# A change to a kernel

A Trainium2 kernel in Tile for eight cores. Each change is traced through the code before it is run; then its result is given, and at the end why.

## The inputs

From the reference program:

~~~python
kernel_name = 'mk_prb_d1_jaxref_r8_732617'
~~~

The reference program's inputs, by name, type and shape, before any split over the cores:

~~~text
L0_attn_x: bfloat16 [4, 1024, 256]
L0_attn_w_qkv: bfloat16 [6144, 256]
L0_attn_w_out: bfloat16 [256, 2048]
L0_ffn_up_kernel: bfloat16 [256, 1024]
L0_ffn_up_bias: bfloat16 [1024]
L0_ffn_down_kernel: bfloat16 [1024, 256]
L0_ffn_down_bias: bfloat16 [256]
~~~

## The kernel

This version passes the check below.

~~~python
import math
import numpy as np
import concourse.bass as bass
import concourse.tile as tile
from concourse import mybir
from concourse.replica_groups import get_cc_xor_peer_info
BF = mybir.dt.bfloat16
F16 = mybir.dt.float16
F32 = mybir.dt.float32
I32 = mybir.dt.int32
U16 = mybir.dt.uint16
ACT = mybir.ActivationFunctionType
ALU = mybir.AluOpType
AX = mybir.AxisListType
S = 1024
D = 256
HD = 128
NH = 8
SCALE = 1.0 / math.sqrt(HD)
SHIFT = 16.0
ORDER = [(h, q) for h in range(5) for q in range(2)] + [(h, q) for q in range(2) for h in range(5, 8)]
def input_shard_spec():
    b = ("core_a", "core_b")
    return {
        "L0_attn_x": (b, None, None),
        "L0_attn_w_out": (None, "hbm"),
        "L0_ffn_up_kernel": (None, "hbm"),
        "L0_ffn_up_bias": ("hbm",),
        "L0_ffn_down_kernel": ("hbm", None),
    }
def _tables():
    inv = 1.0 / 10000.0 ** (np.arange(0, HD, 2, dtype=np.float64) / HD)
    pos = np.arange(S).reshape(128, 8).T.reshape(-1)
    f = np.outer(inv, pos.astype(np.float64))
    cos = np.concatenate([np.cos(f), np.cos(f)], 0)
    sin = np.concatenate([np.sin(f), -np.sin(f)], 0)
    return [a.astype(np.float16) for a in (np.eye(128), cos, sin)]
def kernel(tc, ins, outs):
    nc = tc.nc
    out = outs[0]
    x, wqkv, wout = ins["L0_attn_x"], ins["L0_attn_w_qkv"], ins["L0_attn_w_out"]
    upk, upb = ins["L0_ffn_up_kernel"], ins["L0_ffn_up_bias"]
    dnk, dnb = ins["L0_ffn_down_kernel"], ins["L0_ffn_down_bias"]
    eyeh_d, cos_d, sin_d = [
        nc.inline_tensor(a, name=n) for a, n in zip(_tables(), ("eyeh_c", "cos_c", "sin_c"))
    ]
    from contextlib import ExitStack
    with ExitStack() as st:
        cst = st.enter_context(tc.sbuf_pool(name="cst", bufs=1))
        shr = st.enter_context(tc.sbuf_pool(name="shr", bufs=1))
        work = st.enter_context(tc.sbuf_pool(name="work", bufs=2))
        pps = st.enter_context(tc.sbuf_pool(name="pp", bufs=2))
        ps_s = st.enter_context(tc.psum_pool(name="ps_s", bufs=2))
        ps_o = st.enter_context(tc.psum_pool(name="ps_o", bufs=1))
        ps_m = st.enter_context(tc.psum_pool(name="ps_m", bufs=2))
        V, A, P, G = nc.vector, nc.scalar, nc.tensor, nc.gpsimd
        A.preload_act_table_set("natural_log_exp_and_others")
        x_sb = cst.tile([128, 8, D], BF, name="x_sb")
        xr = x[0].rearrange("(p t) d -> p t d", p=128)
        eyeh = cst.tile([128, 128], F16, name="eyeh")
        cos = cst.tile([128, S], F16, name="cos")
        sin = cst.tile([128, S], F16, name="sin")
        wT = cst.tile([128, 2, 24 * 128], BF, name="wT")
        woT = cst.tile([128, NH, D], BF, name="woT")
        nc.sync.dma_start(out=x_sb[:, 0:4], in_=xr[:, 0:4])
        nc.sync.dma_start(out=x_sb[:, 4:8], in_=xr[:, 4:8])
        nc.scalar.dma_start(out=eyeh[:], in_=eyeh_d[:])
        nc.scalar.dma_start(out=sin[:], in_=sin_d[:])
        nc.scalar.dma_start(out=cos[:], in_=cos_d[:])
        pid = nc.sync.partition_id()
        half = pid % 2
        def load_w(g, a, b):
            nc.sync.dma_start_transpose(
                out=wT[:, :, (g * 8 + a) * 128 : (g * 8 + b) * 128],
                in_=wqkv[bass.ds(half * 1024 + g * 2048 + a * 128, (b - a) * 128), :],
            )
        load_w(1, 0, 1)
        load_w(0, 0, 1)
        load_w(2, 0, 4)
        load_w(1, 1, 4)
        load_w(0, 1, 4)
        load_w(2, 4, 8)
        load_w(1, 4, 8)
        load_w(0, 4, 8)
        nc.sync.dma_start_transpose(out=woT[:], in_=wout[:, :])
        ff = cst.tile([128, 2048], BF, name="ff")
        nc.sync.dma_start(
            out=ff[:, 0:1024].rearrange("p (t n) -> p t n", t=2),
            in_=upk[:, :].rearrange("(t p) n -> p t n", p=128),
        )
        nc.sync.dma_start(
            out=ff[:, 1024:2048].rearrange("p (t n) -> p t n", t=4),
            in_=dnk[:, :].rearrange("(t p) n -> p t n", p=128),
        )
        ub_b = cst.tile([128, 4], BF, name="ub_b")
        with nc.allow_non_contiguous_dma("bias"):
            nc.sync.dma_start(out=ub_b[:], in_=upb[:].rearrange("(t p) -> p t", p=128))
        db_b = cst.tile([128, D], BF, name="db_b")
        nc.sync.dma_start(out=db_b[:], in_=dnb[:].partition_broadcast(128))
        ub = cst.tile([128, 4], F32, name="ub")
        db_h = cst.tile([128, D], F32, name="db_h")
        shift = cst.tile([128, 1], F32, name="shift")
        nc.gpsimd.memset(shift[:], -SHIFT)
        eps = cst.tile([128, 1], F32, name="eps")
        nc.gpsimd.memset(eps[:], 1e-5)
        st.enter_context(
            tc.manual_schedule(
                engines={
                    mybir.EngineType.PE,
                    mybir.EngineType.Activation,
                    mybir.EngineType.DVE,
                    mybir.EngineType.Pool,
                }
            )
        )
        st6 = cst.tile([128, 8, 6], F32, name="st6")
        mv = cst.tile([128, 8, 2], F32, name="mv")
        lnv = cst.tile([128, 8], F32, name="lnv")
        rstd = cst.tile([128, 8], F32, name="rstd")
        xn = cst.tile([128, 8, D], F16, name="xn")
        xnT = cst.tile([128, 2, S], F16, name="xnT")
        v_sb = cst.tile([128, 8, NH, 130], F16, name="v_sb")
        G.memset(v_sb[:, :, :, 128:129], 1.0)
        qk = cst.tile([128, 2 * NH, S], F16, name="qk")
        oT = cst.tile([128, NH, S], F16, name="oT")
        rcp = cst.tile([128, NH, 8], F32, name="rcp")
        hT = cst.tile([128, 4, S], BF, name="hT")
        yres = cst.tile([128, 8, D], F32, name="yres")
        ysend = cst.tile([128, 8, D], BF, name="ysend")
        fq = cst.tile([128, 2048], BF, name="fq")
        def ln_stats(t0, n):
            for t in range(t0, t0 + n):
                V.bn_stats(st6[:, t], x_sb[:, t])
        def ln_aggr(t0):
            for t in range(t0, t0 + 4):
                V.bn_aggr(mv[:, t], st6[:, t])
            ln_rstd(t0)
        def ln_rstd(t0):
            sl = slice(t0, t0 + 4)
            A.activation(lnv[:, sl], mv[:, sl, 1], ACT.Ln, bias=eps[:])
            A.activation(rstd[:, sl], lnv[:, sl], ACT.Exp, scale=-0.5)
        def ln_apply(t0):
            for t in range(t0, t0 + 4):
                V.tensor_scalar(
                    xn[:, t], x_sb[:, t], mv[:, t, 0:1], rstd[:, t : t + 1], ALU.subtract, ALU.mult
                )
        def xn_transpose(t0):
            pt = ps_m.tile([128, 2, 4, 128], F16, name="pt", tag="m")
            for t in range(4):
                for d in range(2):
                    P.transpose(pt[:, d, t], xn[:, t0 + t, d * 128 : (d + 1) * 128], eyeh[:])
            src = pt[:].rearrange("p d t c -> p d (t c)")
            dst = xnT[:, :, t0 * 128 : t0 * 128 + 512]
            A.activation(dst[:, 0], src[:, 0], ACT.Copy)
            V.tensor_copy(dst[:, 1], src[:, 1])
        def residual(t):
            V.scalar_tensor_tensor(yres[:, t], x_sb[:, t], 0.5, db_h[:], ALU.mult, ALU.add)
        def v_proj(g, t):
            pv = ps_m.tile([128, 512], F32, name="pv", tag="m")
            for d in range(2):
                P.matmul(
                    pv[:],
                    lhsT=xnT[:, d, t * 128 : (t + 1) * 128],
                    rhs=wT[:, d, 2048 + g * 512 : 2560 + g * 512],
                    start=d == 0,
                    stop=d == 1,
                )
            dst = v_sb[:, t, g * 4 : g * 4 + 4, 0:128]
            src = pv[:].rearrange("p (h e) -> p h e", h=4)
            if t % 2:
                V.tensor_copy(dst, src)
            else:
                A.activation(dst, src, ACT.Copy)
        raws = {}
        def qk_proj(o, n):
            if o not in raws:
                raws[o] = work.tile([128, S], F16, name="raw", tag="raw")
            pq = ps_m.tile([128, 512], F32, name="pq", tag="m")
            for d in range(2):
                P.matmul(
                    pq[:],
                    lhsT=wT[:, d, o * 128 : (o + 1) * 128],
                    rhs=xnT[:, d, n * 512 : (n + 1) * 512],
                    start=d == 0,
                    stop=d == 1,
                )
            A.activation(raws[o][:, n * 512 : (n + 1) * 512], pq[:], ACT.Copy)
        def rope(o, sl, ce, ae):
            raw = raws[o]
            w = sl.stop - sl.start
            rot = work.tile([128, S], F16, name="rot", tag="rot")
            cs = work.tile([128, S], F16, name="cs", tag="cs")
            V.tensor_tensor(rot[0:64, :w], raw[64:128, sl], sin[64:128, sl], ALU.mult)
            V.tensor_tensor(rot[64:128, :w], raw[0:64, sl], sin[0:64, sl], ALU.mult)
            ce.tensor_tensor(cs[:, :w], raw[:, sl], cos[:, sl], ALU.mult)
            ae.tensor_tensor(qk[:, o, sl], cs[:, :w], rot[:, :w], ALU.add)
        s_of, p_of, o_of = {}, {}, {}
        def unit(i):
            return ORDER[i // 4] + (i % 4,)
        def scores(i):
            scores_mm(i)
            scores_exp(i)
        def scores_mm(i):
            h, qb, p = unit(i)
            if p == 0:
                p_of[h, qb] = pps.tile([128, 8, 512], BF, name="pT", tag="pT")
            s = s_of[i] = ps_s.tile([128, 2, 512], F32, name="s", tag="s")
            for j in range(2):
                kt = 2 * p + j
                P.matmul(
                    s[:, j],
                    lhsT=qk[:, NH + h, kt * 128 : (kt + 1) * 128],
                    rhs=qk[:, h, qb * 512 : (qb + 1) * 512],
                    start=True,
                    stop=True,
                )
        def scores_exp(i):
            h, qb, p = unit(i)
            A.activation(
                p_of[h, qb][:, 2 * p : 2 * p + 2],
                s_of.pop(i)[:],
                ACT.Exp,
                bias=shift[:],
                scale=SCALE,
            )
        def values(i, kts=None):
            h, qb, p = unit(i)
            if p == 0:
                o_of[h, qb] = [
                    ps_o.tile([128, 512], F32, name=f"po{k}", tag=f"po{k}") for k in range(2)
                ]
            for k in range(2):
                values_half(h, qb, k, kts or (2 * p, 2 * p + 1))
                if p == 3:
                    normalize(h, qb, k)
        def values_half(h, qb, k, kts):
            po, pT = o_of[h, qb][k], p_of[h, qb]
            for kt in kts:
                for q in range(2):
                    qt = 2 * k + q
                    P.matmul(
                        po[:, q * 129 : q * 129 + 129],
                        lhsT=pT[:, kt, qt * 128 : (qt + 1) * 128],
                        rhs=v_sb[:, kt, h, 0:129],
                        start=(kt == 0 and q == 0),
                        stop=(kt == 7),
                        skip_group_check=True,
                    )
        on_of = {}
        def normalize(h, qb, k):
            pov = o_of[h, qb][k][:, 0:258].rearrange("p (q e) -> p q e", e=129)
            r = rcp[:, h, qb * 4 + 2 * k : qb * 4 + 2 * k + 2]
            V.reciprocal(r, pov[:, :, 128])
            if k == 0:
                on_of[h, qb] = work.tile([128, 4, 128], F16, name="on", tag="on")
            V.tensor_tensor(
                on_of[h, qb][:, 2 * k : 2 * k + 2],
                pov[:, :, 0:128],
                r.unsqueeze(2).to_broadcast([128, 2, 128]),
                ALU.mult,
            )
        def o_transpose(h, qb, qts=range(4), eng=None):
            if ORDER.index((h, qb)) < 9:
                nc.sync.dma_start_transpose(
                    out=oT[:, h, qb * 512 : (qb + 1) * 512].rearrange("p (a b) -> p a b", a=4),
                    in_=on_of[h, qb][:].rearrange("p a b -> p (a b)"),
                )
                return
            pt = ps_m.tile([128, 4, 128], F16, name="pt", tag="m")
            for qt in qts:
                P.transpose(pt[:, qt], on_of[h, qb][:, qt], eyeh[:])
            a, b = qts[0], qts[-1] + 1
            dst = oT[:, h, qb * 512 + a * 128 : qb * 512 + b * 128]
            src = pt[:, a:b].rearrange("p a b -> p (a b)")
            if eng is A:
                A.activation(dst, src, ACT.Copy)
            else:
                V.tensor_copy(dst, src)
        def quantize_ops():
            T = shr.tile([128, 64, 32], BF, name="qT", offset=0)
            X = shr.tile([128, 64, 32], BF, name="qX", offset=4096)
            B = shr.tile([128, 64, 32], BF, name="qA", offset=8192)
            N = shr.tile([128, 64, 32], BF, name="qN", offset=12288)
            L = shr.tile([128, 64, 32], BF, name="qL", offset=16384)
            am = cst.tile([128, 64], F32, name="am")
            sc = cst.tile([128, 64], F32, name="sc")
            rs = cst.tile([128, 64], F32, name="rs")
            u = lambda ap: ap.bitcast(U16)
            ops = []
            for c in range(4):
                b = slice(16 * c, 16 * c + 16)
                f = slice(512 * c, 512 * c + 512)
                t, x_, a, n, l = T[:, b], X[:, b], B[:, b], N[:, b], L[:, b]
                am_, sc_, rs_ = am[:, b], sc[:, b], rs[:, b]
                bc = lambda ap: ap.unsqueeze(2).to_broadcast([128, 16, 32])
                ops += [
                    lambda t=t, f=f: V.transpose(t.rearrange("p a b -> p (a b)"), ff[:, f]),
                    lambda t=t, am_=am_: V.tensor_reduce(
                        am_, t, AX.X, ALU.max, apply_absolute_value=True
                    ),
                    lambda am_=am_: V.tensor_scalar(am_, am_, 1e-30, None, ALU.max),
                    lambda am_=am_, sc_=sc_: V.tensor_scalar(
                        sc_.bitcast(I32), am_.bitcast(I32), 0x7F800000, None, ALU.bitwise_and
                    ),
                    lambda sc_=sc_: V.tensor_scalar(sc_, sc_, 0.25, None, ALU.mult),
                    lambda sc_=sc_, rs_=rs_: V.reciprocal(rs_, sc_),
                    lambda x_=x_, t=t, rs_=rs_: V.tensor_tensor(x_, t, bc(rs_), ALU.mult),
                    lambda x_=x_, a=a: V.tensor_scalar(u(a), u(x_), 0x7FFF, None, ALU.bitwise_and),
                    lambda n=n, a=a: V.tensor_scalar(u(n), u(a), 32.0, None, ALU.add),
                    lambda n=n: V.tensor_scalar(u(n), u(n), 0x7FC0, None, ALU.bitwise_and),
                    lambda n=n: V.tensor_scalar(n, n, 1.0, 6.0, ALU.max, ALU.min),
                    lambda l=l, a=a: V.tensor_scalar(l, a, 0.25, 0.5, ALU.is_ge, ALU.mult),
                    lambda a=a: V.tensor_scalar(a, a, 0.75, 0.5, ALU.is_ge, ALU.mult),
                    lambda l=l, a=a: V.tensor_tensor(l, l, a, ALU.add),
                    lambda n=n, l=l: V.scalar_tensor_tensor(n, n, -1.0, l, ALU.add, ALU.add),
                    lambda x_=x_: V.tensor_scalar(u(x_), u(x_), 0x8000, None, ALU.bitwise_and),
                    lambda n=n, x_=x_: V.tensor_tensor(u(n), u(n), u(x_), ALU.bitwise_or),
                    lambda t=t, n=n, sc_=sc_: V.tensor_tensor(t, n, bc(sc_), ALU.mult),
                    lambda t=t, f=f: V.transpose(fq[:, f], t.rearrange("p a b -> p (a b)")),
                ]
            return ops
        upq = fq[:, 0:1024].rearrange("p (t n) -> p t n", t=2)
        dnq = fq[:, 1024:2048].rearrange("p (t n) -> p t n", t=4)
        def ffn_up(f, n):
            ph = ps_m.tile([128, 512], F32, name="ph", tag="m")
            for d in range(2):
                P.matmul(
                    ph[:],
                    lhsT=upq[:, d, f * 128 : (f + 1) * 128],
                    rhs=xnT[:, d, n * 512 : (n + 1) * 512],
                    start=d == 0,
                    stop=d == 1,
                )
            A.activation(
                hT[:, f, n * 512 : (n + 1) * 512], ph[:], ACT.Gelu_apprx_tanh, bias=ub[:, f : f + 1]
            )
        def project(t, heads, ffn, dst):
            py = ps_m.tile([128, D], F32, name="py", tag="m")
            ts_ = slice(t * 128, (t + 1) * 128)
            mm = [(hT[:, f, ts_], dnq[:, f]) for f in range(4 if ffn else 0)]
            mm += [(oT[:, h, ts_], woT[:, h]) for h in heads]
            for k, (a, b) in enumerate(mm):
                P.matmul(py[:], lhsT=a, rhs=b, start=k == 0, stop=k == len(mm) - 1)
            V.tensor_tensor(dst[:, t], py[:], yres[:, t], ALU.add)
        def project_last(c):
            ts = (4 + 2 * c, 5 + 2 * c)
            py = ps_s.tile([128, 2, 512], F32, name="s", tag="s")[:, 0]
            for j, t in enumerate(ts):
                P.matmul(
                    py[:, j * D : (j + 1) * D],
                    lhsT=oT[:, 7, t * 128 : (t + 1) * 128],
                    rhs=woT[:, 7],
                    start=True,
                    stop=True,
                )
            sl = slice(ts[0], ts[1] + 1)
            V.tensor_tensor(
                ysend[:, sl], py.rearrange("p (a b) -> p a b", a=2), yres[:, sl], ALU.add
            )
        spans = [(0, 4), (4, 6), (6, 8)]
        pair, gath, off = [], [], 0
        for c, (t0, t1) in enumerate(spans):
            n = (t1 - t0) * D
            pair.append(shr.tile([128, n], BF, name=f"pair{c}", offset=off))
            gath.append(shr.tile([128, 4, n], BF, name=f"gath{c}", offset=off + 2 * n))
            off += 10 * n
        osum = cst.tile([128, 8, D], BF, name="osum")
        outv = out[:].rearrange("b (p t) d -> p b t d", p=128)
        groups = [list(range(8))]
        def route(arm, r, to):
            me = arm.logical - arm.logical % 8 + r
            return get_cc_xor_peer_info(me, r ^ to, node_id_4=arm.node_id_4)
        def arrivals(arm, senders, to):
            return sum(bin(route(arm, k, to).peer_dma_mask).count("1") for k in senders)
        def send(cc, arm, c, to, dst, src, sem):
            via = route(arm, arm.logical % 8, to)
            cc.remote_dma(
                dst,
                src,
                remote_sem=sem,
                pid=via.peer_pid,
                routing_id=via.peer_routing_id,
                dma_engine_mask=via.peer_dma_mask,
            )
        def flat(t, c):
            return t[:, spans[c][0] : spans[c][1]].rearrange("p a b -> p (a b)")
        def hop1(cc, chunks):
            for arm in tc.SwitchCoreId([mybir.EngineType.Pool], n=128):
                r = arm.logical % 8
                if r % 2:
                    for c in chunks:
                        send(cc, arm, c, r - 1, pair[c][:], flat(ysend, c), cc.sems[c])
                else:
                    cc.wait_entry_barrier(synchronizes=[])
                    for c in chunks:
                        cc.wait_inc(cc.sems[c], arrivals(arm, [r + 1], r), acquire=[pair[c][:]])
        def add_pair(c):
            V.tensor_tensor(flat(osum, c), flat(ysend, c), pair[c][:], ALU.add)
        def hop2(cc, chunks):
            for arm in tc.SwitchCoreId([mybir.EngineType.Pool], n=128):
                r = arm.logical % 8
                if r == 0:
                    for c in chunks:
                        n = arrivals(arm, (2, 4, 6), 0)
                        cc.wait_inc(cc.sems[3 + c], n, acquire=[gath[c][:]])
                elif r % 2 == 0:
                    for c in chunks:
                        send(cc, arm, c, 0, gath[c][:, r // 2], flat(osum, c), cc.sems[3 + c])
        def store(c):
            t0, t1 = spans[c]
            nc.scalar.dma_start(out=outv[:, 0, t0:t1], in_=osum[:, t0:t1])
            nc.sync.dma_start(
                out=outv[:, 1:4, t0:t1],
                in_=gath[c][:, 1:4].rearrange("p b (t d) -> p b t d", d=D),
            )
        ln_stats(0, 4)
        ln_aggr(0)
        ln_stats(4, 2)
        ln_apply(0)
        ln_stats(6, 2)
        xn_transpose(0)
        ln_aggr(4)
        qk_proj(NH, 0)
        qk_proj(0, 0)
        ln_apply(4)
        rope(NH, slice(0, 512), V, V)
        xn_transpose(4)
        rope(0, slice(0, 512), G, V)
        qk_proj(NH, 1)
        rope(NH, slice(512, 1024), V, V)
        v_proj(0, 0)
        v_proj(0, 1)
        scores(0)
        scores(1)
        qk_proj(0, 1)
        rope(0, slice(512, 1024), V, V)
        v_proj(0, 2)
        v_proj(0, 3)
        fill = {i: [] for i in range(64)}
        late = {i: [] for i in range(64)}
        fill[1] += [lambda: v_proj(0, 4), lambda: v_proj(0, 5)]
        fill[2] += [lambda: v_proj(0, 6), lambda: v_proj(0, 7)]
        for h, s0 in ((1, 0), (2, 6), (3, 14), (4, 22), (5, 26), (6, 30), (7, 34)):
            for k, o in enumerate((NH + h, h)):
                for n in range(2):
                    fill[s0 + 2 * k + n] += [lambda o=o, n=n: qk_proj(o, n)]
                late[s0 + 2 * k + 1] += [
                    lambda o=o, e=V if h == 1 else G: rope(o, slice(0, S), e, e)
                ]
        for t, i in enumerate((10, 11, 12, 13, 18, 19, 20, 21)):
            fill[i] += [lambda t=t: v_proj(1, t)]
        for u in range(15):
            h, qb = ORDER[u]
            fill[4 * u + 5] += [lambda h=h, qb=qb: o_transpose(h, qb)]
        for t in range(8):
            late[39 + t // 2] += [lambda t=t: residual(t)]
        qops = quantize_ops()
        i = 4
        while qops:
            for _ in range(3 if i % 4 == 0 else 2):
                if qops:
                    late[i] += [qops.pop(0)]
            i += 1
        for t, i in ((4, 48), (5, 56), (6, 59), (7, 60)):
            fill[i] += [lambda t=t: project(t, [], True, yres)]
        for t in range(4):
            fill[(52, 53, 54, 54)[t] + 1] += [lambda t=t: project(t, range(NH), True, ysend)]
        for t, i in ((4, 61), (5, 62), (6, 62), (7, 63)):
            fill[i] += [lambda t=t: project(t, range(4, 7), False, yres)]
        late[2] += [
            lambda: G.tensor_copy(ub[:], ub_b[:]),
            lambda: G.tensor_scalar(db_h[:], db_b[:], 0.5, None, ALU.mult),
        ]
        late[46] += [lambda t=t: G.memset(t[:], 0.0) for t in pair + gath]
        cc = []
        def open_exchange():
            cc.append(
                st.enter_context(
                    tc.collective(
                        replica_groups=groups, shared_outs=[e[:] for e in pair + gath], sems=6
                    )
                )
            )
        late[49] += [open_exchange]
        late[55] += [lambda: hop1(cc[0], [0])]
        late[58] += [lambda: add_pair(0), lambda: hop2(cc[0], [0])]
        late[61] += [lambda: store(0)]
        W = 44
        for i in range(64):
            if i == W:
                ffn_up(0, 0)
                ffn_up(1, 0)
                values(W)
                values(W + 1)
                scores_mm(W + 2)
                scores_mm(W + 3)
                for k in range(2, 8):
                    ffn_up(k % 4, k // 4)
                for t in range(4, 8):
                    project(t, range(4), False, yres)
                scores_exp(W + 2)
                scores_exp(W + 3)
                for f in fill[W] + fill[W + 1] + late[W] + late[W + 1]:
                    f()
                continue
            if i == W + 1:
                continue
            if i + 2 < 64:
                scores(i + 2)
            for f in fill[i]:
                f()
            if i < 62:
                values(i)
            elif i == 62:
                values_half(7, 1, 0, (4, 5))
            else:
                values_half(7, 1, 0, (6, 7))
                normalize(7, 1, 0)
                values_half(7, 1, 1, range(4, 8))
                normalize(7, 1, 1)
            for f in late[i]:
                f()
        o_transpose(7, 1, range(0, 2), A)
        project_last(0)
        o_transpose(7, 1, range(2, 4), A)
        project_last(1)
        hop1(cc[0], [1, 2])
        add_pair(1)
        add_pair(2)
        hop2(cc[0], [1, 2])
        store(1)
        store(2)
~~~

## The check

Each version is built for the chip and then run in the instruction-level simulator with its race detector on. The run must end, and the outputs must be finite and agree with the reference within bounds. A version can fail by a data race, a semaphore race, a deadlock, NaN or inf, wrong values, a read of memory that it has not written, or a refusal by the build. The simulator fills memory that was never written with NaN and refuses most reads of bytes that still belong to an earlier tile. Tile gives a tile its slot at its first write; tiles of one tag take their slots in the order in which the code first writes them, while other ready work may be reordered; a deadlock over slots is found when the kernel is built.

## Change 1, to the kernel above

~~~diff
--- before.py
+++ after.py
@@ -62,8 +62,8 @@
         sin = cst.tile([128, S], F16, name="sin")
         wT = cst.tile([128, 2, 24 * 128], BF, name="wT")
         woT = cst.tile([128, NH, D], BF, name="woT")
-        nc.sync.dma_start(out=x_sb[:, 0:4], in_=xr[:, 0:4])
-        nc.sync.dma_start(out=x_sb[:, 4:8], in_=xr[:, 4:8])
+        for t in range(0, 8, 2):
+            nc.sync.dma_start(out=x_sb[:, t : t + 2], in_=xr[:, t : t + 2])
         nc.scalar.dma_start(out=eyeh[:], in_=eyeh_d[:])
         nc.scalar.dma_start(out=sin[:], in_=sin_d[:])
         nc.scalar.dma_start(out=cos[:], in_=cos_d[:])
@@ -99,6 +99,8 @@
         nc.sync.dma_start(out=db_b[:], in_=dnb[:].partition_broadcast(128))
         ub = cst.tile([128, 4], F32, name="ub")
         db_h = cst.tile([128, D], F32, name="db_h")
+        zero = cst.tile([128, 512], F16, name="zero")
+        nc.gpsimd.memset(zero[:], 0.0)
         shift = cst.tile([128, 1], F32, name="shift")
         nc.gpsimd.memset(shift[:], -SHIFT)
         eps = cst.tile([128, 1], F32, name="eps")
@@ -117,6 +119,7 @@
         mv = cst.tile([128, 8, 2], F32, name="mv")
         lnv = cst.tile([128, 8], F32, name="lnv")
         rstd = cst.tile([128, 8], F32, name="rstd")
+        nmr = cst.tile([128, 8], F32, name="nmr")
         xn = cst.tile([128, 8, D], F16, name="xn")
         xnT = cst.tile([128, 2, S], F16, name="xnT")
         v_sb = cst.tile([128, 8, NH, 130], F16, name="v_sb")
@@ -140,10 +143,20 @@
             A.activation(lnv[:, sl], mv[:, sl, 1], ACT.Ln, bias=eps[:])
             A.activation(rstd[:, sl], lnv[:, sl], ACT.Exp, scale=-0.5)
         def ln_apply(t0):
-            for t in range(t0, t0 + 4):
+            sl = slice(t0, t0 + 4)
+            V.scalar_tensor_tensor(nmr[:, sl], mv[:, sl, 0], -1.0, rstd[:, sl], ALU.mult, ALU.mult)
+            for t in (t0 + 2, t0 + 3):
+                A.activation(
+                    xn[:, t], x_sb[:, t], ACT.Identity, bias=nmr[:, t : t + 1], scale=rstd[:, t : t + 1]
+                )
+            for t in (t0, t0 + 1):
                 V.tensor_scalar(
                     xn[:, t], x_sb[:, t], mv[:, t, 0:1], rstd[:, t : t + 1], ALU.subtract, ALU.mult
                 )
+        def warm_up():
+            pw = ps_m.tile([128, 512], F32, name="pw", tag="m")
+            for _ in range(10):
+                P.matmul(pw[:], lhsT=zero[:, 0:128], rhs=zero[:], start=True, stop=True)
         def xn_transpose(t0):
             pt = ps_m.tile([128, 2, 4, 128], F16, name="pt", tag="m")
             for t in range(4):
@@ -413,6 +426,7 @@
                 out=outv[:, 1:4, t0:t1],
                 in_=gath[c][:, 1:4].rearrange("p b (t d) -> p b t d", d=D),
             )
+        warm_up()
         ln_stats(0, 4)
         ln_aggr(0)
         ln_stats(4, 2)
@@ -429,25 +443,25 @@
         qk_proj(NH, 1)
         rope(NH, slice(512, 1024), V, V)
         v_proj(0, 0)
-        v_proj(0, 1)
         scores(0)
+        v_proj(0, 2)
         scores(1)
         qk_proj(0, 1)
+        v_proj(0, 1)
         rope(0, slice(512, 1024), V, V)
-        v_proj(0, 2)
         v_proj(0, 3)
         fill = {i: [] for i in range(64)}
         late = {i: [] for i in range(64)}
         fill[1] += [lambda: v_proj(0, 4), lambda: v_proj(0, 5)]
         fill[2] += [lambda: v_proj(0, 6), lambda: v_proj(0, 7)]
-        for h, s0 in ((1, 0), (2, 6), (3, 14), (4, 22), (5, 26), (6, 30), (7, 34)):
+        for h, s0 in ((1, 0), (2, 4), (3, 10), (4, 16), (5, 22), (6, 28), (7, 34)):
             for k, o in enumerate((NH + h, h)):
                 for n in range(2):
                     fill[s0 + 2 * k + n] += [lambda o=o, n=n: qk_proj(o, n)]
                 late[s0 + 2 * k + 1] += [
                     lambda o=o, e=V if h == 1 else G: rope(o, slice(0, S), e, e)
                 ]
-        for t, i in enumerate((10, 11, 12, 13, 18, 19, 20, 21)):
+        for t, i in enumerate((8, 9, 14, 15, 20, 21, 26, 27)):
             fill[i] += [lambda t=t: v_proj(1, t)]
         for u in range(15):
             h, qb = ORDER[u]
@@ -457,11 +471,11 @@
         qops = quantize_ops()
         i = 4
         while qops:
-            for _ in range(3 if i % 4 == 0 else 2):
+            for _ in range(2 - i % 2):
                 if qops:
                     late[i] += [qops.pop(0)]
             i += 1
-        for t, i in ((4, 48), (5, 56), (6, 59), (7, 60)):
+        for t, i in ((4, 56), (5, 57), (6, 59), (7, 60)):
             fill[i] += [lambda t=t: project(t, [], True, yres)]
         for t in range(4):
             fill[(52, 53, 54, 54)[t] + 1] += [lambda t=t: project(t, range(NH), True, ysend)]
@@ -505,10 +519,10 @@
                 continue
             if i == W + 1:
                 continue
+            for f in fill[i]:
+                f()
             if i + 2 < 64:
                 scores(i + 2)
-            for f in fill[i]:
-                f()
             if i < 62:
                 values(i)
             elif i == 62:
~~~

### Trace

1. The diff, in order.
 - The load of `x_sb` goes from two DMAs to four, two row blocks each.
 - `zero` [128,512] F16 and its Pool memset are new, as is `nmr` [128,8] F32.
 - `ln_apply` computes `nmr` on V, does blocks t0+2 and t0+3 on A, and does t0 and t0+1 on V.
 - `warm_up` writes `pw` in `ps_m` tag "m" with ten matmuls and is called first.
 - In the prologue `v_proj(0, 1)` and `v_proj(0, 2)` move around `scores(0)` and `scores(1)`.
 - The start slots of heads 2 to 6 and the `v_proj(1, t)` slots move.
 - The quantize rate becomes `2 - i % 2` per slot.
 - `project(4, [], True, yres)` goes from 48 to 56, and t=5 from 56 to 57.
 - In the loop `fill[i]` now runs before `scores(i + 2)`.

2. Loads. `range(0, 8, 2)` gives t = 0, 2, 4, 6, so slices 0:2, 2:4, 4:6, 6:8 cover all eight blocks. `bn_stats(st6[:, t], x_sb[:, t])` reads one block, inside one of those slices. Tile generates the semaphores for these DMAs. Closed.

3. `warm_up`. Is `zero` written before it is read? `nc.gpsimd.memset(zero[:], 0.0)` writes the whole tile earlier in the program, and Tile orders the PE read after it. The output is 512 fp32, one bank, with `start=True` each time, so no old PSUM data is added. Banks: `ps_s` 2×2, `ps_o` 2, `ps_m` 2, total 8. `pw` shares tag "m" and adds none. It has no reader, so its slot is released after PE's writes. Closed.

4. `ln_apply`. `nmr` = (mean × -1) × rstd, and `Identity` gives rstd·x - mean·rstd, equal to the V form (x - mean)·rstd. `mv[:, sl, 0]` comes from `bn_aggr` and `rstd[:, sl]` from A's Exp, both emitted by `ln_aggr(t0)` before. Both inputs of the new V operation start at partition 0, so the quadrant hazard for two SBUF inputs does not arise. The bias and scale are [128,1] per-partition operands, which ScalarE accepts. The Trainium skill's ScalarE page states that identity appears in every table set, so the preloaded set serves it. Blocks t0..t0+3 are all written before `xn_transpose(t0)`. Closed.

5. Prologue order. `scores(0)` reads K columns 0:256 and Q 0:512; `scores(1)` reads K columns 256:512. `rope(NH, slice(0, 512), V, V)` and `rope(0, slice(0, 512), G, V)` precede both. `v_sb` blocks 0 to 3 are written before the loop's `values(0)`. Each "m" tile has its reader in the same function, so a slot waits only on earlier instructions. Closed.

6. Head slots. Do the ropes land before the first scores? Head 2: projections at 4..7, ropes in `late[5]` and `late[7]`; its first unit, 16, is scored at i=14. Head 4: ropes in `late[17]` and `late[19]`; unit 32 at i=30. Head 6: `late[29]` and `late[31]`; unit 44 is ORDER index 11, scored at i=42. Head 7 is unchanged, with `late[37]` before unit 48. `v_proj(1, t)` ends at 27, before head 4's `values(32)`. Each head's two raws are consumed before the tag "raw" comes round. Closed.

7. `fill` ahead of `scores`. Could a fill need something from `scores(i + 2)`? Projections, transposes and `project` read qk inputs, `on`, `oT`, `hT` and `fq`, none written by scores. For the second-last trip i=62, `project(5..6, range(4, 7), ...)` needs head 6, q=1, transposed at fill[61]. That `o_transpose` is appended before the `project` entries of slot 61. Closed. `pT` slot for unit 4u, scored at i=4u-2, needs `values(4u-5)`, emitted one trip or more before. Closed.

8. Quantize rate. One chunk has 19 lambdas, so four chunks have 76. The loop starts at i=4 and places 2 on even slots and 1 on odd ones.
 - Through `late[43]`: 20×2 + 20×1 = 60.
 - The trip i=44 runs `late[W] + late[W + 1]`: 63.
 - Through 47: 66. Through 49: 69. Through 51: 72. Through 53: 75.
 - `late[54]`: the 76th, `V.transpose(fq[:, f], ...)` with c=3, f = 1536:2048.

 The old rate, 9 per four slots, placed 75 through `late[36]` and the last in `late[37]`.

9. Who reads `fq` and when? `ffn_up` at i=44 reads `upq` = `fq[:, 0:1024]`, chunks 0 and 1, finished as operations 19 and 38. Chunk 2 ends at operation 57, within the 60. The trip at 44 also calls `project(t, range(4), False, yres)`, which takes no `dnq`. So that trip closes.

10. The remaining `dnq` readers. `project(t, [], True, yres)` is at 56, 57, 59, 60, all after `late[54]`. `project(t, range(NH), True, ysend)` has slots `(52, 53, 54, 54)[t] + 1` = 53, 54, 55, 55. With `ffn` true it takes `dnq[:, f]` for f = 0..3. `dnq` is `fq[:, 1024:2048]` with four rows of 256, so f=2 and f=3 are columns 1536:2048, chunk 3 exactly.
 - i=53: `project(0)` runs in fill, with 74 operations placed. Columns 1536:2048 have had no writer.
 - i=54: `project(1)` runs in fill; `late[54]`, holding the only writer, comes after it in the same trip.
 - i=55: `project(2)` and `project(3)` read written data.

 Can the dependency tracker put the write first? The read comes before the write in the program, so the only edge between them holds V's write back behind PE's read. PE is also under `manual_schedule`. `fq` is a `cst` tile whose only writer is that lambda per chunk, so those bytes hold the NaN fill. PE multiplies `hT` by it into `py`, and `ysend` blocks 0 and 1 follow.

11. The shared region. `pair` and `gath` sit at offsets 0 to 20480 of `shr`, the same bytes as `qT`, `qX`, `qA`, `qN`, `qL`. `late[46]` zeroes them on Pool, while chunk 3 still uses the q tiles until `late[54]`. Under slot release, Pool's memset would hold until V's last q access. V up to 54 takes nothing from Pool after `late[37]`, and `add_pair(0)` is at 58, so the printed lines show no cycle on the engine queues. `open_exchange` at `late[49]` comes in between; what `tc.collective` demands of other engines at that place is not shown here. If it closes a block, the release is on the wrong side and the build could stop on slots. That stays possible, not shown.

12. Space. The large tiles with `work`, `pp` and `shr` come to about 180 KiB, and the new ones add about 1 KiB, well under the roughly 208 KiB usable. Closed.

13. Weighing. The certain fault is step 10: the slower quantize schedule ends at `late[54]`, yet `project(0)` and `project(1)` consume chunk 3 of `fq` at 53 and 54. It holds on every schedule that keeps program order. The `shr` overlap of step 11 might stop the build earlier, as a deadlock, but rests on what is not shown. The expected failure is a read of never-written `fq` columns, whose NaN would otherwise surface in rows of blocks 0 and 1.

Verdict before the run: it reads memory that it has not written, or goes out of bounds (chance of passing: 3 in 100).

### Result

The version read memory that it had not written, or went out of bounds.

~~~text
concourse.bass_interp.WorkerFailure: Worker process crashed during simulation: 1 (exit code 1), 2 (exit code 1), 3 (exit code 1), 4 (exit code 1), 5 (exit code 1), 6 (exit code 1), 7 (exit code 1), 8 (exit code 1)
Worker 1 raised RuntimeError: Attempt to read data for sbuf tensor fq_172 (id: 34) accessed memory that's uninitialized
(The other workers' errors are in this exception's `raised`, and on stderr.)
~~~

## Trying a fix

Step 10 found this: the uninitialized SBUF tensor `fq_172` in Worker 1's message is `fq`, whose chunk 3 `project(0)` and `project(1)` read before `late[54]`. A repair must finish all 76 operations sooner; mending the rate also clears them before the `late[46]` memsets of the shared bytes.

~~~diff
--- before.py
+++ after.py
@@ -472,5 +472,5 @@
         i = 4
         while qops:
-            for _ in range(2 - i % 2):
+            for _ in range(2):
                 if qops:
                     late[i] += [qops.pop(0)]
~~~

Two operations in every slot from 4 place all 76 by `late[41]`. Chunks 0 and 1 are written by `late[22]`, before `ffn_up` at 44, and chunk 3 is written well before the first `dnq` read at 53. The last use of the q tiles also precedes the `late[46]` memsets, as in the passing kernel. No space is added. The remaining risk is a fault in the moved projections or the new `ln_apply` that the crash hid; their order traces clean. Chance of passing: 91 in 100.

The patched version passed the check.

The run confirms the order and the build; it was not run on a chip. The patch cures the fault: `late[41]` now holds the last write of `fq`. It gives up part of the slower spread, two per slot instead of three per two. "A repair must finish all 76 operations sooner" is false: moving `project(0)` and `project(1)` to slot 55, after `late[54]`, would also mend the order; that was not run.

## Why change 1 failed

Tile takes its dependencies from program order, so a read printed ahead of the only write waits for nothing; this follows from the code. Before the change the last write, in `late[37]`, came 11 slots before the first `dnq` read, `project(4, [], True, yres)` in `fill[48]`, a distance that nothing but the rate and the readers' slots kept. A chip would be harmed too: PE would multiply by whatever bytes lay in those columns, giving wrong `ysend` blocks 0 and 1 (not run).

The trace in hindsight. The forecast before the first run was right. Steps 8 to 10 decided it, and their counts stand.

Step 5 is false at "Each "m" tile has its reader in the same function": `pw` from `warm_up` has none, as step 3 itself notes; nothing turned on it.

Step 11 rested on what `tc.collective` demands, which is not shown here. Its build deadlock did not occur, since the run reached simulation. In the failing version `open_exchange` in `late[49]` comes before operations 70 to 76; whether that would hang it later in simulation is not shown. The patched version does not test it, because there the last operation comes in `late[41]`, before the memsets in `late[46]`.

To carry over. When work handed out over loop slots is slowed, recount the slot of its last item and compare it with the first reader of what that item writes, counting whether fills run before lates in the same trip.
